# A change to a kernel

A Trainium2 kernel in Tile for eight cores. Each change is traced through the code before it is run; then its result is given, and at the end why.

## The inputs

From the reference program:

~~~python
kernel_name = 'mk_seq_postln_d1_jaxref_r8_1ad984'
~~~

The reference program's inputs, by name, type and shape, before any split over the cores:

~~~text
L0_attn_x: bfloat16 [8, 512, 256]
L0_attn_Wq: bfloat16 [256, 256]
L0_attn_Wk: bfloat16 [64, 256]
L0_attn_Wv: bfloat16 [64, 256]
L0_attn_Wo: bfloat16 [256, 256]
L0_ffn_w_gate: bfloat16 [256, 1024]
L0_ffn_w_up: bfloat16 [256, 1024]
L0_ffn_w_down: bfloat16 [1024, 256]
~~~

## The kernel

This version passes the check below.

~~~python
import numpy as np
import ml_dtypes
import concourse.bass as bass
import concourse.tile as tile
from concourse import mybir
BF = mybir.dt.bfloat16
F32 = mybir.dt.float32
A = mybir.AluOpType
F = mybir.ActivationFunctionType
SCALE = 8.0 ** -0.5
EPS = 1e-5
S, D, H, G = 512, 256, 32, 8
SETS = [(0, 0), (0, 1), (0, 2), (1, 0), (1, 1), (1, 2), (2, 0), (2, 1)]
BLOCKS = [(0, 128), (128, 128), (256, 128), (384, 64), (448, 64)]
def input_shard_spec():
    return {"L0_attn_x": (("core_a", "core_b", "hbm"), None, None)}
def _consts():
    ident = np.eye(128, dtype=np.float32)
    pq = np.zeros((128, 256), np.float32)
    for i in range(3):
        for r in range(4):
            for d in range(8):
                rho, col = 32 * i + 8 * r + d, 32 * r + 8 * i + d
                pq[rho, col] = 1.0
                e, sgn = (d - 4, 1.0) if d >= 4 else (d + 4, -1.0)
                pq[32 * i + 8 * r + e, 128 + col] = sgn
    pkv = np.zeros((128, 192), np.float32)
    for g in range(G):
        for d in range(8):
            c = 8 * g + d
            pkv[c, c] = 1.0
            e, sgn = (d - 4, 1.0) if d >= 4 else (d + 4, -1.0)
            pkv[8 * g + e, 64 + c] = sgn
            pkv[64 + c, 128 + c] = 1.0
    sel = np.zeros((128, 8, 128), np.float32)
    ones = np.zeros((128, 24), np.float32)
    par_of = (np.arange(128) // 32) % 2
    ones[:, 16] = par_of == 0
    ones[:, 17] = par_of == 1
    for s, (t, i) in enumerate(SETS):
        for r in range(4):
            for d in range(8):
                sel[8 * s + d, s, 32 * r + 8 * i + d] = 1.0
                sel[64 + 8 * s + d, s, 32 * r + 8 * i + d] = 1.0
            ones[32 * r + 24 + i, 2 * s + r % 2] = 1.0
            ones[32 * r + 27 + i, 2 * s + r % 2] = 1.0
    inv = 1.0 / 10000.0 ** (np.arange(0, 8, 2, dtype=np.float32) / 8)
    fr = np.einsum("i,j->ij", np.arange(S, dtype=np.float32), inv.astype(np.float32))
    emb = np.concatenate([fr, fr], -1)
    cos = np.tile(np.cos(emb).T, (16, 1))
    sin = np.tile(np.sin(emb).T, (16, 1))
    kcs = np.concatenate([cos[:64], sin[64:]], 0)
    return ident, pq, pkv, ones, cos, sin, kcs, sel
def kernel(tc, ins, outs):
    nc = tc.nc
    out = outs[0]
    x = ins["L0_attn_x"]
    ident, pq, pkv, ones, cos, sin, kcs, sel = _consts()
    bf = ml_dtypes.bfloat16
    cat = lambda *ps: np.ascontiguousarray(np.concatenate(ps, 1))
    c_a = nc.inline_tensor(cat(ident, pkv).astype(bf), name="c_a")
    c_b = nc.inline_tensor(cat(kcs).astype(bf), name="c_b")
    c_c = nc.inline_tensor(cat(pq, cos[:, :128], sin[:, :128], sel[:, 0, :]).astype(bf), name="c_c")
    c_d = nc.inline_tensor(cat(cos[:, 128:], sin[:, 128:]).astype(bf), name="c_d")
    c_e = nc.inline_tensor(np.ascontiguousarray(sel[:, 1:].reshape(128, 896)).astype(bf), name="c_e")
    c_f = nc.inline_tensor(np.ascontiguousarray(ones), name="c_f")
    import contextlib
    with contextlib.ExitStack() as es:
        cp = es.enter_context(tc.tile_pool(name="const", bufs=1))
        wp = es.enter_context(tc.tile_pool(name="work", bufs=2))
        pp = es.enter_context(tc.tile_pool(name="probs", bufs=4))
        psS = es.enter_context(tc.tile_pool(name="psS", bufs=2, space=bass.MemoryType.PSUM))
        psM = es.enter_context(tc.tile_pool(name="psM", bufs=4, space=bass.MemoryType.PSUM))
        ms = contextlib.ExitStack()
        ms.enter_context(tc.manual_schedule(engines={mybir.EngineType.PE, mybir.EngineType.Activation, mybir.EngineType.DVE, mybir.EngineType.Pool}))
        ca = cp.tile([128, 320], BF, name="ca")
        kcst = cp.tile([128, S], BF, name="kcst")
        cc_ = cp.tile([128, 640], BF, name="cc_")
        trig = cp.tile([128, 2, 384], BF, name="trig")
        selt = cp.tile([128, 7, 128], BF, name="selt")
        onesf = cp.tile([128, 24], F32, name="onesf")
        xs = cp.tile([128, 4, D], BF, name="xs")
        wq = cp.tile([96, 3, D], BF, name="wq")
        wkv = cp.tile([128, D], BF, name="wkv")
        wo = cp.tile([128, 2, D], BF, name="wo")
        wg = cp.tile([128, 2, 1024], BF, name="wg")
        wu = cp.tile([128, 2, 1024], BF, name="wu")
        wd = cp.tile([128, 2, 4, D], BF, name="wd")
        xv = x[0, :, :].rearrange("(t p) d -> p t d", p=128)
        nc.scalar.dma_start(out=ca[:], in_=c_a[:, :])
        nc.sync.dma_start(out=wkv[:64, :], in_=ins["L0_attn_Wk"][:, :])
        nc.sync.dma_start(out=wkv[64:, :], in_=ins["L0_attn_Wv"][:, :])
        nc.scalar.dma_start(out=xs[:, 0:2, :], in_=xv[:, 0:2, :])
        nc.sync.dma_start(out=xs[:, 2:4, :], in_=xv[:, 2:4, :])
        nc.scalar.dma_start(out=kcst[:], in_=c_b[:, :])
        nc.sync.dma_start(out=wq[:, 0:2, :], in_=ins["L0_attn_Wq"][0:192, :].rearrange("(t p) d -> p t d", p=96))
        nc.sync.dma_start(out=cc_[:], in_=c_c[:, :])
        nc.sync.dma_start(out=onesf[:], in_=c_f[:, :])
        nc.sync.dma_start(out=wq[:64, 2, :], in_=ins["L0_attn_Wq"][192:256, :])
        nc.sync.dma_start(out=selt[:], in_=c_e[:, :].rearrange("p (a s) -> p a s", a=7))
        nc.sync.dma_start(out=trig[:], in_=c_d[:, :].rearrange("p (a s) -> p a s", a=2))
        nc.sync.dma_start(out=wo[:], in_=ins["L0_attn_Wo"][:, :].rearrange("(t p) d -> p t d", p=128))
        nc.sync.dma_start(out=wg[:], in_=ins["L0_ffn_w_gate"][:, :].rearrange("(t p) i -> p t i", p=128))
        nc.sync.dma_start(out=wu[:], in_=ins["L0_ffn_w_up"][:, :].rearrange("(t p) i -> p t i", p=128))
        nc.sync.dma_start(out=wd[:], in_=ins["L0_ffn_w_down"][:, :].rearrange("(h j r) n -> j h r n", h=2, r=4))
        idt = ca[:, 0:128]
        pkvt = ca[:, 128:320]
        pqt = cc_[:, 0:256]
        trig0 = cc_[:, 256:512].rearrange("p (a s) -> p a s", a=2)
        sel0 = cc_[:, 512:640]
        zero = cp.tile([128, 512], BF, name="zero")
        nc.vector.memset(zero[:], 0.0)
        mhalf = cp.tile([128, 1], F32, name="mhalf")
        nc.gpsimd.memset(mhalf[:], -0.5)
        id2 = cp.tile([128, 128], BF, name="id2")
        nc.gpsimd.tensor_scalar(id2[:], idt, 2.0, None, op0=A.mult)
        xT = cp.tile([128, 2, S], BF, name="xT")
        wqT = cp.tile([128, 3, 2, 256], BF, name="wqT")
        wkvT = cp.tile([128, 2, 192], BF, name="wkvT")
        woT = cp.tile([128, 2, D], BF, name="woT")
        QT = cp.tile([128, 3, S], BF, name="QT")
        KR = cp.tile([128, S], BF, name="KR")
        KF = cp.tile([128, 8, S], BF, name="KF")
        KP = [[cp.tile([128, S], BF, name="KP%d_%d" % (i, j)) for j in range(2)] for i in range(8)]
        V = cp.tile([128, 4, G, 9], BF, name="V")
        nc.gpsimd.memset(V[:, :, :, 8:9], 1.0)
        work = [0.0]
        def mm(o_, l_, r_, start, stop):
            nc.tensor.matmul(o_, l_, r_, start=start, stop=stop)
            n = 1
            for k in r_.shape[1:]:
                n *= k
            work[0] += n * l_.shape[0] / 128.0
        def tr(o_, i_, id_):
            nc.tensor.transpose(o_, i_, id_)
            work[0] += i_.shape[1] * i_.shape[0] / 128.0
        def warm(dst, n):
            nc.tensor.matmul(dst, zero[:, 0:128], zero[:, 0:n], start=True, stop=True)
            work[0] += n
        du = psM.tile([128, 512], F32, name="du", tag="om")
        for _ in range(6):
            warm(du[:], 512)
        pkw = psM.tile([128, 2, 192], F32, name="pkw", tag="om")
        for kt in range(2):
            mm(pkw[:, kt, :], wkv[:, kt * 128:(kt + 1) * 128], pkvt, True, True)
        nc.vector.tensor_copy(wkvT[:], pkw[:])
        pt = [psM.tile([128, 2, 256], BF, name="ptx", tag="om") for _ in range(2)]
        for hf in range(2):
            for tt in range(2):
                for kt in range(2):
                    tr(pt[hf][:, kt, tt * 128:(tt + 1) * 128], xs[:, 2 * hf + tt, kt * 128:(kt + 1) * 128], idt)
        nc.vector.tensor_copy(xT[:, :, 0:256], pt[0][:])
        nc.scalar.copy(xT[:, :, 256:512], pt[1][:])
        scA = psS.tile([128, 1024], F32, name="sc", tag="sc")
        scB = psS.tile([128, 1024], F32, name="sc", tag="sc")
        def wq_t(t, dst):
            n = 96 if t < 2 else 64
            for kt in range(2):
                mm(dst[:, kt * 256:(kt + 1) * 256], wq[:n, t, kt * 128:(kt + 1) * 128], pqt[:n, :], True, True)
        def q_mm(t, c0, cn, da, dr):
            for o_, lo in ((da, 0), (dr, 128)):
                for kt in range(2):
                    mm(o_, wqT[:, t, kt, lo:lo + 128], xT[:, kt, c0:c0 + cn], kt == 0, kt == 1)
        def q_rope(dst, pa, pr, shape, cos_, sin_):
            ta = wp.tile([128, 384], BF, name="ta")
            tb = wp.tile([128, 384], BF, name="tb")
            n = 1
            for k in shape:
                n *= k
            va, vb = ta[:, 0:n], tb[:, 0:n]
            if len(shape) == 2:
                va, vb = (v.rearrange("p (t q) -> p t q", t=shape[0]) for v in (va, vb))
            nc.vector.tensor_tensor(va, pa, cos_, op=A.mult)
            nc.vector.tensor_tensor(vb, pr, sin_, op=A.mult)
            nc.vector.tensor_tensor(dst, va, vb, op=A.add)
        pka = psM.tile([128, 512], F32, name="pka", tag="om")
        for hf in range(2):
            for kt in range(2):
                mm(pka[:, hf * 256:(hf + 1) * 256], wkvT[:, kt, 0:128], xT[:, kt, hf * 256:(hf + 1) * 256], kt == 0, kt == 1)
        for hf in range(2):
            cs = slice(hf * 256, (hf + 1) * 256)
            nc.vector.tensor_tensor(KR[:, cs], pka[:, cs], kcst[:, cs], op=A.mult)
        wq_t(0, scA[:, 0:512])
        nc.scalar.copy(wqT[:, 0].rearrange("p k c -> p (k c)"), scA[:, 0:512])
        wq_t(1, scA[:, 512:1024])
        nc.scalar.copy(wqT[:, 1].rearrange("p k c -> p (k c)"), scA[:, 512:1024])
        pk = psM.tile([128, 512], F32, name="pk", tag="om")
        mm(pk[:], sel0, KR[:], True, True)
        q_mm(0, 0, 128, scB[:, 0:128], scB[:, 128:256])
        wq_t(2, scB[:, 512:1024])
        nc.scalar.activation(KP[0][0][:], pk[:], F.Identity, scale=onesf[:, 16:17], bias=onesf[:, 0:1])
        q_rope(QT[:, 0, 0:128], scB[:, 0:128], scB[:, 128:256], (128,), trig0[:, 0, :], trig0[:, 1, :])
        nc.scalar.copy(wqT[:, 2].rearrange("p k c -> p (k c)"), scB[:, 512:1024])
        nc.vector.tensor_scalar(KP[0][1][:], pk[:], onesf[:, 17:18], onesf[:, 1:2], op0=A.mult, op1=A.add)
        def setup_rest():
            def kp_set(s, tag, engs):
                pk = psM.tile([128, 512], F32, name="pk", tag="om")
                mm(pk[:], selt[:, s - 1, :], KR[:], True, True)
                nc.vector.tensor_copy(KF[:, s, :], pk[:])
                for par in range(2):
                    engs[par].tensor_scalar(KP[s][par][:], KF[:, s, :], onesf[:, 16 + par:17 + par], onesf[:, 2 * s + par:2 * s + par + 1], op0=A.mult, op1=A.add)
            kp_set(1, "u", (nc.vector, nc.vector))
            pv = psM.tile([128, 4, 64], F32, name="pv", tag="om")
            for kt in range(4):
                for k2 in range(2):
                    mm(pv[:, kt, :], xT[:, k2, kt * 128:(kt + 1) * 128], wkvT[:, k2, 128:192], k2 == 0, k2 == 1)
            nc.vector.tensor_copy(V[:, :, :, 0:8], pv[:].rearrange("p k (g d) -> p k g d", g=G))
            yield
            kp_set(2, "om", (nc.vector, nc.gpsimd))
            yield
            kp_set(3, "om", (nc.gpsimd, nc.gpsimd))
            yield
            pa = psM.tile([128, 2, 128], F32, name="pa", tag="om")
            pr = psM.tile([128, 2, 128], F32, name="pr", tag="om")
            for t in (1, 2):
                q_mm(t, 0, 128, pa[:, t - 1, :], pr[:, t - 1, :])
            q_rope(QT[:, 1:3, 0:128], pa[:], pr[:], (2, 128), *(trig0[:, k:k + 1, :].to_broadcast([128, 2, 128]) for k in range(2)))
            yield
            tag = ["g", "u"]
            for step in (4, 5, "q0", 6, "q1", 7, "q2"):
                if isinstance(step, int):
                    kp_set(step, "om", (nc.gpsimd, nc.gpsimd))
                else:
                    t = int(step[1])
                    pa = psM.tile([128, 384], F32, name="pa", tag="om")
                    pr = psM.tile([128, 384], F32, name="pr", tag="om")
                    for o_, lo in ((pa, 0), (pr, 128)):
                        for kt in range(2):
                            mm(o_[:], wqT[:, t, kt, lo:lo + 128], xT[:, kt, 128:512], kt == 0, kt == 1)
                        if lo == 0:
                            yield
                    q_rope(QT[:, t, 128:512], pa[:], pr[:], (384,), trig[:, 0, :], trig[:, 1, :])
                yield
            woP = cp.tile([128, 2, 2, 128], BF, name="woP")
            for ot in range(2):
                nc.gpsimd.tensor_copy(woP[:, ot].rearrange("p j (h d) -> p j h d", d=8), wo[:, ot, :].rearrange("p (h j d) -> p j h d", j=2, d=8))
            yield
            pt = psM.tile([128, 2, D], BF, name="pto", tag="om")
            for kt in range(2):
                for ot in range(2):
                    tr(pt[:, kt, ot * 128:(ot + 1) * 128], woP[:, ot, kt, :], idt)
            nc.vector.tensor_copy(woT[:], pt[:])
        def scores_exp(b0, bn, heads, pad):
            sc = psS.tile([128, 1024], F32, name="sc", tag="sc")
            if pad > 0:
                warm(sc[:, 0:pad], pad)
            scv = sc[:].rearrange("p (b k j q) -> p b k j q", b=2, k=4, q=bn)
            for kt in range(4):
                for j in range(len(heads) // 2):
                    for b in range(2):
                        s, r = divmod(heads[j], 4)
                        p = 64 * b
                        mm(scv[:, b, kt, j, :], KP[s][r][p:p + 64, kt * 128:(kt + 1) * 128],
                           QT[p:p + 64, SETS[s][0], b0:b0 + bn], True, True)
            pr = pp.tile([128, 1024], BF, name="pr")
            nc.scalar.activation(pr[:], sc[:], F.Exp, scale=SCALE)
            return pr[:].rearrange("p (b k n) -> p b k n", b=2, k=4)
        def av(o, pr, heads, bn):
            for b in range(2):
                h = heads[0] + 2 * b
                for kt in range(4):
                    mm(o[:, h if bn == 128 else h // 2, :], pr[:, b, kt, :], V[:, kt, h // 4, :], kt == 0, kt == 3)
        def layernorm(dst, y, bn, eps):
            st = wp.tile([128, 6], F32, name="st")
            mv = wp.tile([128, 2], F32, name="mv")
            ve = wp.tile([128, 1], F32, name="ve")
            rs = wp.tile([128, 1], F32, name="rs")
            nc.vector.bn_stats(st[:bn, :], y)
            nc.vector.bn_aggr(mv[:bn, :], st[:bn, :])
            nc.vector.tensor_scalar(ve[:bn, :], mv[:bn, 1:2], eps, None, op0=A.add)
            nc.gpsimd.tensor_tensor(rs[:bn, :], ve[:bn, :], mhalf[:bn, :], op=A.pow)
            nc.vector.tensor_scalar(dst, y, mv[:bn, 0:1], rs[:bn, :], op0=A.subtract, op1=A.mult)
        ffn_done = [0]
        tail = [False]
        def post(bi, o):
            b0, bn = BLOCKS[bi]
            last = bi == len(BLOCKS) - 1
            def gap(n=1):
                for _ in range(n):
                    yield
            nh = H if bn == 128 else H // 2
            rd = wp.tile([128, H], F32, name="rd")
            on = wp.tile([128, 256], BF, name="on")
            nc.vector.reciprocal(rd[:, :nh], o[:, :, 8])
            if bn == 128:
                onv = on[:].rearrange("p (j h d) -> p h j d", j=2, d=8)
                ov = o[:].rearrange("p (h j) e -> p h j e", j=2)[:, :, :, 0:8]
                rv = rd[:].rearrange("p (h j) -> p h j", j=2).unsqueeze(3).to_broadcast([128, 16, 2, 8])
            else:
                onv = on[:, 0:128].rearrange("p (h d) -> p h d", d=8)
                ov = o[:, :, 0:8]
                rv = rd[:, :nh].unsqueeze(2).to_broadcast([128, nh, 8])
            nc.vector.tensor_tensor(onv, ov, rv, op=A.mult)
            yield from gap(3 if bn == 128 else 2)
            pt = psM.tile([128, 2, 128], BF, name="pt2", tag="om")
            if bn == 128:
                for j in range(2):
                    tr(pt[:, j, :], on[:, j * 128:(j + 1) * 128], idt)
            else:
                tr(pt[:, :, 0:64], on[:, 0:128], idt)
            oT = wp.tile([128, 2, 128], BF, name="oT")
            nc.vector.tensor_copy(oT[:, :, :bn], pt[:, :, :bn])
            yield from gap()
            pw = psM.tile([128, D], F32, name="pwo", tag="om")
            for kt in range(2):
                mm(pw[:bn, kt * 128:(kt + 1) * 128], xT[:, kt, b0:b0 + bn], idt, kt == 0, False)
            for kt in range(2):
                mm(pw[:bn, :], oT[:, kt, :bn], woT[:, kt, :], False, kt == 1)
            x1 = wp.tile([128, D], BF, name="x1", bufs=3)
            layernorm(x1[:bn, :], pw[:bn, :], bn, EPS)
            yield from gap(3)
            pt = psM.tile([128, 2, 128], BF, name="pt3", tag="om")
            for kt in range(2):
                tr(pt[:, kt, :bn], x1[:bn, kt * 128:(kt + 1) * 128], idt[:bn, :bn])
            x1T = wp.tile([128, 2, 128], BF, name="x1T")
            nc.vector.tensor_copy(x1T[:, :, :bn], pt[:, :, :bn])
            yield from gap()
            hs = []
            def up_half(pool_tile, w, hf, r0):
                for r in (r0, r0 + 1):
                    for kt in range(2):
                        mm(pool_tile[:, r, :bn], w[:, kt, bass.ds(hf * 512 + r, 128, step=4)], x1T[:, kt, :bn], kt == 0, kt == 1)
            while ffn_done[0] < bi:
                yield
            for hf in range(2):
                if last:
                    gu = psS.tile([128, 2, 4, 128], F32, name="gu", tag="sc")
                    pg, pu = gu[:, 0], gu[:, 1]
                else:
                    pg = psM.tile([128, 4, 128], F32, name="pg", tag="om")
                up_half(pg, wg, hf, 0)
                yield from gap()
                up_half(pg, wg, hf, 2)
                yield from gap()
                th = wp.tile([128, 4, 128], F32, name="th")
                silu = tail[0]
                if silu:
                    nc.scalar.activation(th[:, :, :bn], pg[:, :, :bn], F.Silu)
                else:
                    nc.scalar.activation(th[:, :, :bn], pg[:, :, :bn], F.Tanh, scale=0.5)
                if not last:
                    pu = psM.tile([128, 4, 128], F32, name="pu", tag="om")
                up_half(pu, wu, hf, 0)
                yield from gap()
                up_half(pu, wu, hf, 2)
                h = wp.tile([128, 4, 128], F32, name="h")
                a = wp.tile([128, 4, 128], F32, name="a")
                if silu:
                    nc.vector.scalar_tensor_tensor(h[:, :, :bn], th[:, :, :bn], 2.0, pu[:, :, :bn], op0=A.mult, op1=A.mult)
                    nc.scalar.activation(a[:, :, :bn], h[:, :, :bn], F.Abs)
                else:
                    g1 = wp.tile([128, 4, 128], F32, name="g1")
                    nc.vector.scalar_tensor_tensor(g1[:, :, :bn], th[:, :, :bn], 1.0, pg[:, :, :bn], op0=A.add, op1=A.mult)
                    nc.vector.tensor_tensor(h[:, :, :bn], g1[:, :, :bn], pu[:, :, :bn], op=A.mult)
                    nc.vector.tensor_scalar(a[:, :, :bn].bitcast(mybir.dt.int32), h[:, :, :bn].bitcast(mybir.dt.int32), 0x7FFFFFFF, None, op0=A.bitwise_and)
                mx = wp.tile([128, 2, 128], F32, name="mx")
                mn = wp.tile([128, 2, 128], F32, name="mn")
                av_ = a[:].rearrange("p (u v) q -> p u v q", v=2)
                nc.vector.tensor_tensor(mx[:, :, :bn], av_[:, :, 0, :bn], av_[:, :, 1, :bn], op=A.max)
                nc.vector.tensor_tensor(mn[:, :, :bn], av_[:, :, 0, :bn], av_[:, :, 1, :bn], op=A.min)
                lo = wp.tile([128, 128], F32, name="lo")
                hi = wp.tile([128, 128], F32, name="hi")
                th2 = wp.tile([128, 128], F32, name="th2")
                nc.vector.tensor_tensor(lo[:, :bn], mx[:, 0, :bn], mx[:, 1, :bn], op=A.min)
                nc.vector.tensor_tensor(hi[:, :bn], mn[:, 0, :bn], mn[:, 1, :bn], op=A.max)
                nc.vector.tensor_tensor(th2[:, :bn], lo[:, :bn], hi[:, :bn], op=A.max)
                mk = wp.tile([128, 4, 128], BF, name="mk")
                nc.vector.tensor_tensor(mk[:, :, :bn], a[:, :, :bn], th2[:, :bn].unsqueeze(1).to_broadcast([128, 4, bn]), op=A.is_ge)
                hh = wp.tile([128, 4, 128], BF, name="hh", tag="hh", bufs=3)
                (nc.vector if last and hf else nc.gpsimd).tensor_tensor(hh[:, :, :bn], mk[:, :, :bn], h[:, :, :bn], op=A.mult)
                hs.append(hh)
            ffn_done[0] += 1
            yield from gap(2)
            pd = psM.tile([128, D], F32, name="pd", tag="om")
            for kt in range(2):
                mm(pd[:bn, kt * 128:(kt + 1) * 128], x1T[:, kt, :bn], id2[:], kt == 0, False)
            for hf in range(2):
                for r in range(4):
                    mm(pd[:bn, :], hs[hf][:, r, :bn], wd[:, hf, r, :], False, hf == 1 and r == 3)
                if hf == 0:
                    yield from gap(4)
            ob = wp.tile([bn, D], BF, name="ob", tag="ob%d" % bi, bufs=1)
            every = cp.tile([bn, 8, D], BF, name="every%d" % bi)
            layernorm(ob[:bn, :], pd[:bn, :], bn, 4 * EPS)
            with tc.collective(replica_groups=[list(range(8))], shared_outs=[every[:]], sems=1) as cc:
                (recv,) = cc.sems
                cc.remote_dma_broadcast_einops(every[:], ob[:], remote_sem=recv, repeat="R p f -> S p R f")
                cc.wait_inc(recv, 16, acquire=[every[:]])
            nc.sync.dma_start(out=out[:, b0:b0 + bn, :].rearrange("r p f -> p r f"), in_=every[:bn])
            yield
        chunks = []
        for bi, (b0, bn) in enumerate(BLOCKS):
            if bn == 128:
                hl = [[4 * s + par, 4 * s + par + 2] for s in range(8) for par in range(2)]
            else:
                hl = [[4 * s + r for r in range(4)] for s in range(8)]
            for heads in hl:
                chunks.append((bi, b0, bn, heads, heads is hl[-1]))
        LAG = 2
        os_, prs = {}, {}
        active = [setup_rest()]
        def advance():
            for g in reversed(list(active)):
                if next(g, "end") == "end":
                    active.remove(g)
        def do_av(c):
            bi, b0, bn, heads, last = chunks[c]
            if bi not in os_:
                os_[bi] = psM.tile([128, H if bn == 128 else H // 2, 9], F32, name="o", tag="om")
            av(os_[bi], prs.pop(c), heads, bn)
            if last:
                active.append(post(bi, os_[bi]))
        for c, (bi, b0, bn, heads, last) in enumerate(chunks):
            pad = 0 if c == 0 else int(min(512, max(0, 950 - work[0])))
            work[0] = -pad
            prs[c] = scores_exp(b0, bn, heads, pad)
            if c >= LAG:
                do_av(c - LAG)
            advance()
        for c in range(len(chunks) - LAG, len(chunks)):
            do_av(c)
        ms.close()
        tail[0] = True
        while active:
            for g in reversed(list(active)):
                with tc.high_priority() if g is active[-1] else contextlib.nullcontext():
                    if next(g, "end") == "end":
                        active.remove(g)
~~~

## The check

Each version is built for the chip and then run in the instruction-level simulator with its race detector on. The run must end, and the outputs must be finite and agree with the reference within bounds. A version can fail by a data race, a semaphore race, a deadlock, NaN or inf, wrong values, a read of memory that it has not written, or a refusal by the build. The simulator fills memory that was never written with NaN and refuses most reads of bytes that still belong to an earlier tile. Tile gives a tile its slot at its first write; tiles of one tag take their slots in the order in which the code first writes them, while other ready work may be reordered; a deadlock over slots is found when the kernel is built.

## Change 1, to the kernel above

~~~diff
--- before.py
+++ after.py
@@ -11,7 +11,7 @@
 EPS = 1e-5
 S, D, H, G = 512, 256, 32, 8
 SETS = [(0, 0), (0, 1), (0, 2), (1, 0), (1, 1), (1, 2), (2, 0), (2, 1)]
-BLOCKS = [(0, 128), (128, 128), (256, 128), (384, 64), (448, 64)]
+BLOCKS = [(0, 128), (128, 64), (192, 128), (320, 64), (384, 64), (448, 64)]
 def input_shard_spec():
     return {"L0_attn_x": (("core_a", "core_b", "hbm"), None, None)}
 def _consts():
~~~

### Trace

1. The diff has one hunk, the `BLOCKS` line. It splits the second block into (128, 64) and (192, 128), moves the third 64-wide block to (320, 64), and keeps (384, 64) and (448, 64). Touched: query columns in `QT` and `xT`, the chunk list, the launch time of each `post` after the first, lifetimes in PSUM tag "om" (`bufs=4`), and one more `ob%d`, `every%d` and collective.

2. Coverage: 128+64+128+64+64+64 = 512, with contiguous starts. Chunk counts are 16, 8, 16, 8, 8, 8 = 64. Chunks 0-15 belong to block 0, 16-23 to block 1, 24-39 to block 2, 40-47 to block 3, 48-55 to block 4 and 56-63 to block 5.

3. Is `QT` beyond column 128 written before block 1 reads it at c=16? `setup_rest` yields four times before its step loop, ten times in it (four integer steps, three q steps with two yields each) and once after `woP`. "q2" fills `QT[:, 2, 128:512]` at c=13 and `woT` is copied at c=15. Block 1 starts at c=16, so both writes come earlier in the code.

4. Are shapes right when widths alternate? With bn=64, `scv` has j=2 and q=64, and `h // 2` indexes 16 head pairs. With bn=128, j=1 and o has 32 heads. `is last` depends only on bi=5. Shapes hold.

5. Space: one more `every` costs 8·256·2 = 4096 bytes per partition and `ob` 512 bytes. The large constants, work and probs tiles sum to about 130 KiB, far from the roughly 208 KiB usable.

6. Timing of `post`. Block bi is appended by `do_av` two chunks after its last chunk, and `advance()` steps it in the same trip: post0 at c=17, post1 at 25, post2 at 41, post3 at 49, post4 at 57.
For bn=128, counted from the start: o read 0, pt2 3, pw 4, pt3 7, pg 8-11, pu 10-11, second pg 11-14, second pu 13-14, pd 16-20.
For bn=64 everything after o is one step earlier.

7. Do four "om" slots suffice early? `o2` is live c=26-41.
At c=28 post1's pw is written beside o2 and post0's pg and pu: four. At c=31 pt3 joins o2, second pg, second pu: four.
At c=34 the set is o2, post0's pd (33-37), post1's pg and pu: four. At c=37 it is o2, pd, second pg, second pu: four. This stretch fits exactly, and post1's ffn gate is open, since `ffn_done` became 1 at c=31.

8. Late stretch. post2 finishes its FFN at c=55 (`ffn_done` = 3), and writes pd at c=57; `yield from gap(4)` holds that accumulation until c=61. post3 passes `while ffn_done[0] < bi` at c=56 and writes pg; it fills pg at 57, writes pu at 58, and only at 59 runs `up_half(pu, wu, hf, 2)` and the DVE reads that end pg and pu. Block 5's `o` is first written at c=58 by `do_av(56)` and is read only after chunk 63, in the tail.
After c=58 the live "om" tiles are pd2, pg3, pu3, o5: all four slots.

9. At c=59 the loop is `for g in reversed(list(active))`, active being post2, post3, post4. post4 goes first, at its step 2, and issues `tr(pt[:, :, 0:64], on[:, 0:128], idt)` into a new "pt2" of tag "om". This is a fifth live tile.
Which slot can free? pg3 and pu3 need post3's second `up_half(pu...)`, coded after this transpose on PE. pd2 needs matmuls of c=61. o5 needs the remaining `av` matmuls. All are later PE instructions.

10. Could PE run past the transpose? `tc.manual_schedule` names PE, so the code order is held there, and tiles of one tag take slots in code order. The wait is a cycle: the transpose waits for a slot that only PE work behind it releases. The original list had post2 at 49, post3 at 57, and the last post only in the tail, so pd2 came after the chunk loop and no three posts overlapped this way.

11. Other places: the `hh` (three slots) and `x1T` (two slots) lifetimes raise no earlier block. The collective is repeated with its own tiles and semaphore.

12. Weighing: data mapping and space hold; the slot shortage at c=59 is certain, as it follows from code order alone. The forecast is a slot deadlock over tag "om", found when the kernel is built.

Verdict before the run: it deadlocks (chance of passing: 4 in 100).

### Result

The version deadlocked.

~~~text
concourse.bass_interp.DeadlockException: Deadlock detected!
Tile pt2_2139 (needed by I-2140, InstMatmult from kernel.py::135) is waiting for a slot of tag 'om' of pool 'psM' (bufs=4); all of that tag's slots are held by o_2095, pd_2069, pg_2028, pu_2106.
If the tiles on a line above must be live at the same time, raise bufs= for their tag or give some of them another tag.
Core 0, ins I-2142, InstTensorCopy from kernel.py::302 deadlocked waiting for instruction I-2140, InstMatmult from kernel.py::135 to complete in instruction I-2142
Core 0, ins I-2143, InstMatmult from kernel.py::129 deadlocked waiting for instruction I-2140, InstMatmult from kernel.py::135 to start in instruction I-2143
Core 0, ins I-2144, InstMatmult from kernel.py::129 deadlocked waiting for instruction I-2143, InstMatmult from kernel.py::129 to start in instruction I-2144
Core 0, ins I-2145, InstMatmult from kernel.py::129 deadlocked waiting for instruction I-2144, InstMatmult from kernel.py::129 to start in instruction I-2145
Core 0, ins I-2150, InstTensorScalarPtr from kernel.py::353 deadlocked waiting for instruction I-2142, InstTensorCopy from kernel.py::302 to start in instruction I-2150
Core 0, ins I-2151, InstTensorTensor from kernel.py::354 deadlocked waiting for instruction I-2150, InstTensorScalarPtr from kernel.py::353 to complete in instruction I-2151
Core 0, ins I-2151, InstTensorTensor from kernel.py::354 deadlocked waiting for instruction I-2146, InstMatmult from kernel.py::129 to complete in instruction I-2151
Core 0, ins I-2151, InstTensorTensor from kernel.py::354 deadlocked waiting for instruc
~~~

## Trying a fix

Steps 8 to 10 found it: o_2095, pd_2069, pg_2028 and pu_2106 fill "om" when pt2_2139 is needed by I-2140 at c=59. Matmul I-2143 and its successors wait behind I-2140. Slots cannot grow, since both PSUM pools fill eight banks; pd need not span the gap.

~~~diff
--- before.py
+++ after.py
@@ -378,6 +378,4 @@
                 for r in range(4):
                     mm(pd[:bn, :], hs[hf][:, r, :bn], wd[:, hf, r, :], False, hf == 1 and r == 3)
-                if hf == 0:
-                    yield from gap(4)
             ob = wp.tile([bn, D], BF, name="ob", tag="ob%d" % bi, bufs=1)
             every = cp.tile([bn, 8, D], BF, name="every%d" % bi)
~~~

Each pd is now written and read within one step, so pd2 ends at c=57. At c=59 only o5, pg3, pu3 and pt2 are live: four slots. Recounting c=28, 31, 52, 55 and the tail gives at most four. The hh and x1T tiles are released no later than before and stay within three and two. PE may wait for the second hh, which depends only on earlier code. The sixth collective remains the small unknown. Chance of passing: 90 in 100.

The patched version passed the check.

The run confirms that holding `pd` for one step removes the slot deadlock and that six collectives pass; the patched version was not run on a chip. It cures the fault and keeps the new `BLOCKS`. It gives up the four-trip gap between the halves of the `pd` accumulation in every post, though by recount only post2's gap met c=59. The recounted slot totals are not printed by the run.

## Why change 1 failed

Two rules decide it. The check's text gives slots of a tag in code order, and the code's `manual_schedule` holds both PE and DVE to code order. A slot is therefore lost for good when its last reader is kept, by the order of its own held engine or by the data it waits for, behind the instruction that needs the slot. At c=59 that held for all four holders, `o`, `pd`, `pg` and `pu`, when post4's `pt2` was needed. Before the change, post2 started at c=49 and would write its `pd` only at c=65, after the chunk loop, so c=59 never needed a fifth slot.

On a chip. The build stops while the instructions are being ordered, so no program exists and nothing reaches a chip.

The trace in hindsight. The forecast of a deadlock was right, and steps 8 and 9 decided it by naming the holders and the trip. Step 9 is false in one point, which step 10's account leans on: `pg` does not wait for later PE work. Its matmuls ended at c=57, and its last read, I-2150, takes only `th` and `pg`; the message shows it behind I-2142, so that holder's cycle runs through DVE order. Step 1 words the diff wrongly: the old second and third blocks together became (128, 64), (192, 128) and (320, 64). The passing run of the patched version bears out that the span of `pd` was one of the things that closed the cycle. It also agrees with step 2 on coverage, step 4 on shapes, step 5 on space and step 11 on the added collective.

To carry over. When a change moves the trip at which tiles are first written or last read, as new block widths do, in a kernel whose generators interleave on held engines, recount trip by trip which tiles of a shared PSUM tag are live, and ask whether the instruction that frees a slot is coded after the one that needs it on the same held engine, or waits on another held engine behind a user of it.
